# A change to a kernel

A Trainium2 kernel in Tile for eight cores. Each change is traced through the code before it is run; then its result is given, and at the end why.

## The inputs

From the reference program:

~~~python
kernel_name = 'mk_flamingo_gated_d1_seqx_r8_d6c229'
~~~

The reference program's inputs, by name, type and shape, before any split over the cores:

~~~text
x: bfloat16 [4, 256, 256]
ctx_2048: bfloat16 [4, 256, 256]
g_xattn: bfloat16 [1]
g_ffn: bfloat16 [1]
L0_ffn_gate_w: bfloat16 [8, 256]
L0_ffn_shared_gate_w: bfloat16 [1, 256]
L0_ffn_wg: bfloat16 [8, 176, 256]
L0_ffn_wu: bfloat16 [8, 176, 256]
L0_ffn_wd: bfloat16 [8, 256, 176]
L0_ffn_swg: bfloat16 [704, 256]
L0_ffn_swu: bfloat16 [704, 256]
L0_ffn_swd: bfloat16 [256, 704]
~~~

## The kernel

This version passes the check below.

~~~python
import concourse.tile as tile
from concourse import mybir
from concourse.masks import make_identity
from concourse.replica_groups import get_cc_xor_peer_info
A = mybir.AluOpType
F = mybir.ActivationFunctionType
X = mybir.AxisListType.X
BF = mybir.dt.bfloat16
FP = mybir.dt.float32
U16 = mybir.dt.uint16
U32 = mybir.dt.uint32
I32 = mybir.dt.int32
ET = mybir.EngineType
H = 256
I = 176
E = 8
NR = E * I
NH = 2112
NS = NH - NR
TOP = 1.5 * 2.0 ** 43
MAGIC = 24576.0
def input_shard_spec():
    return {
        "x": (("core_a", "core_b"), "hbm", None),
        "ctx_2048": (("core_a", "core_b"), None, None),
        "L0_ffn_wg": (("core_a", "core_b", "hbm"), None, None),
        "L0_ffn_wu": (("core_a", "core_b", "hbm"), None, None),
        "L0_ffn_wd": (None, ("core_a", "core_b", "hbm"), None),
        "L0_ffn_swd": (("core_a", "core_b", "hbm"), None),
    }
def kernel(tc, ins, outs):
    nc = tc.nc
    v, s, g, te, sp = nc.vector, nc.scalar, nc.gpsimd, nc.tensor, nc.sync
    with tc.sbuf_pool(name="sb", bufs=1) as p, tc.sbuf_pool(name="wk", bufs=2) as wk, \
            tc.psum_pool(name="ps", bufs=1) as pp, tc.psum_pool(name="ps2", bufs=2) as pp2, \
            tc.psum_pool(name="ps3", bufs=2) as pp3, \
            tc.manual_schedule(engines={ET.PE, ET.DVE, ET.Activation, ET.Pool, ET.SP}):
        xin = p.tile([128, H], BF, name="xin")
        cin = p.tile([128, 2, H], BF, name="cin")
        gg = p.tile([128, 2], BF, name="gg")
        gw = p.tile([16, H], BF, name="gw")
        SLOTS = {"A": (0, 3), "B": (3, 5)}
        wn = {(n, c): p.tile([128, b - a, H], BF, name="w%s%s" % (n, c)) for n in "gu" for c, (a, b) in SLOTS.items()}
        rem = p.tile([128, H], BF, name="rem")
        ow = p.tile([88, 2, 2, H], BF, name="ow")
        mw = p.tile([128, 2, 2, I], BF, name="mw")
        wR = p.tile([128, E, 4 * I], BF, name="wR")
        od = p.tile([32, NH], BF, name="od")
        md = p.tile([128, 17, 32], BF, name="md")
        wD = p.tile([128, 8, 17 * 32], BF, name="wD")
        every = p.tile([128, 7, H], BF, name="every")
        zero = p.tile([128, 512], BF, name="zero")
        ident = p.tile([128, 128], BF, name="ident")
        mhalf = p.tile([128, 1], FP, name="mhalf")
        ones = p.tile([4, 128], BF, name="ones")
        v.memset(zero[:], 0.0)
        v.memset(ones[:], 1.0)
        v.memset(mhalf[:], -0.5)
        v.memset(md[64:128, 16], 0.0)
        v.memset(every[:], 0.0)
        sp.dma_start(out=cin[:], in_=ins["ctx_2048"][:].flatten_outer_dims().rearrange("(n p) k -> p n k", p=128))
        s.dma_start(out=xin[:], in_=ins["x"][:].flatten_outer_dims())
        make_identity(nc, ident[:])
        g.dma_start(out=rem[0:64, :], in_=ins["L0_ffn_swg"][640:704, :])
        g.dma_start(out=rem[64:128, :], in_=ins["L0_ffn_swu"][640:704, :])
        g.dma_start(out=od[:, 0:NR].rearrange("h (e i) -> h e i", e=E), in_=ins["L0_ffn_wd"][:].rearrange("e h i -> h e i"))
        g.dma_start(out=od[:, NR:NH], in_=ins["L0_ffn_swd"][:])
        for i, n in enumerate("gu"):
            sp.dma_start(out=ow[:, i], in_=ins["L0_ffn_w" + n][:].flatten_outer_dims().rearrange("(a p) k -> p a k", p=88))
        for c, (a, b) in SLOTS.items():
            for n in "gu":
                sp.dma_start(out=wn[n, c][:], in_=ins["L0_ffn_sw" + n][0:640, :].rearrange("(p a) k -> p a k", a=5)[:, a:b])
        sp.dma_start(out=gg[:, 1:2], in_=ins["g_ffn"][:].partition_broadcast(128))
        with tc.collective(replica_groups=[list(range(8))], shared_outs=[wR[:], wD[:], every[:]], sems=3) as cc:
            def heat(n, w=512):
                for _ in range(n):
                    hot = pp2.tile([128, 512], FP, name="hot", tag="u", bufs=3)
                    te.matmul(hot[:, 0:w], zero[:, 0:128], zero[:, 0:w], start=True, stop=True)
            def copy32(eng, o, i):
                if eng is s:
                    s.copy(o.bitcast(FP), i.bitcast(FP))
                else:
                    v.tensor_copy(o.bitcast(U32), i.bitcast(U32))
            WN = {(n, c): 128 * (b - a) for n in "gu" for c, (a, b) in SLOTS.items()}
            WN["g", "B"] = 384
            wT = {k: p.tile([128, 2, w], BF, name="wT%s%s" % k) for k, w in WN.items()}
            def gu_pe(n, c):
                tp = pp3.tile([128, 2, 384], BF, name="tp", tag="wt")
                w = WN[n, c]
                for j in range(w // 128):
                    src = wn[n, c][:, j] if j < SLOTS[c][1] - SLOTS[c][0] else rem[:]
                    for k in range(2):
                        te.transpose(tp[:, k, j * 128:j * 128 + 128], src[:, k * 128:k * 128 + 128], ident[:])
                return tp
            def gu_cp(n, c, tp, eng=None):
                copy32(eng or s, wT[n, c][:], tp[:, :, 0:WN[n, c]])
            def gu_do(n, c, eng=None):
                gu_cp(n, c, gu_pe(n, c), eng)
            warm = p.tile([128, 1], FP, name="warm")
            s.activation(warm[:], mhalf[:], F.Silu)
            s.dma_start(out=gg[:, 0:1], in_=ins["g_xattn"][:].partition_broadcast(128))
            s.dma_start(out=gw[0:8, :], in_=ins["L0_ffn_gate_w"][:])
            s.dma_start(out=gw[8:9, :], in_=ins["L0_ffn_shared_gate_w"][:])
            heat(4)
            heat(1, 128)
            cTp = pp2.tile([128, 2, 256], BF, name="cTp", tag="g")
            for n in range(2):
                for k in range(2):
                    te.transpose(cTp[:, k, n * 128:n * 128 + 128], cin[:, n, k * 128:k * 128 + 128], ident[:])
            am4 = p.tile([128, 4], BF, name="am4")
            v.tensor_reduce(am4[:], cin[:].rearrange("p n (k c) -> p (n k) c", k=2), axis=X, op=A.max, apply_absolute_value=True)
            st = p.tile([128, 6], FP, name="st")
            mv = p.tile([128, 2], FP, name="mv")
            v.bn_stats(st[:], xin[:])
            heat(1, 128)
            amT = pp.tile([128, 128], BF, name="amT", tag="o")
            te.transpose(amT[0:4, :], am4[:], ident[:])
            v.bn_aggr(mv[:], st[:])
            ve = p.tile([128, 1], FP, name="ve")
            g.tensor_scalar(ve[:], in0=mv[:, 1:2], scalar1=1e-5, scalar2=None, op0=A.add)
            rstd = p.tile([128, 1], FP, name="rstd")
            g.tensor_tensor(rstd[:], in0=ve[:], in1=mhalf[:], op=A.pow)
            r4 = p.tile([128, 1], FP, name="r4")
            g.tensor_scalar(r4[:], in0=rstd[:], scalar1=448.0 / 1e-4, scalar2=None, op0=A.mult)
            d = p.tile([128, 2, 128], FP, name="d")
            amx = p.tile([4, 1], FP, name="amx")
            v.tensor_reduce(amx[:], amT[0:4, :], axis=X, op=A.max)
            v.tensor_scalar(d[:], in0=xin[:].rearrange("p (k c) -> p k c", k=2), scalar1=mv[:, 0:1], scalar2=None, op0=A.subtract)
            dg = p.tile([4, 4], BF, name="dg")
            v.tensor_scalar(dg[:], in0=ident[0:4, 0:4], scalar1=amx[:], scalar2=None, op0=A.mult)
            am = p.tile([128, 2], FP, name="am")
            v.tensor_reduce(am[:], d[:], axis=X, op=A.max, apply_absolute_value=True)
            heat(1, 256)
            tp_o = pp3.tile([128, 2, 2, I], BF, name="tp_o", tag="wt")
            for i in range(2):
                for a in range(2):
                    for k in range(2):
                        te.transpose(tp_o[:, k, i, a * 88:a * 88 + 88], ow[:, i, a, k * 128:k * 128 + 128], ident[0:88, 0:88])
            copy32(s, mw[:], tp_o[:])
            def share(i, every, mine):
                inc = cc.remote_dma_broadcast_einops(every, mine, remote_sem=cc.sems[i], repeat="R p f -> S p R f")
                cc.wait_inc(cc.sems[i], inc, acquire=[every])
            share(0, wR[:], mw[:].rearrange("p k n i -> p (k n i)"))
            heat(1, 256)
            bc = pp.tile([128, 4], FP, name="bc", tag="o")
            te.matmul(bc[:], ones[:], dg[:], start=True, stop=True)
            tg = p.tile([128, 2], FP, name="tg")
            s.activation(tg[:, 0:1], gg[:, 0:1], F.Tanh)
            sw = p.tile([128, 4], FP, name="sw")
            rw = p.tile([128, 4], FP, name="rw")
            ra = p.tile([128, 2], FP, name="ra")
            v.tensor_scalar(sw[:], in0=bc[:], scalar1=1e-6, scalar2=1.0 / 448.0, op0=A.max, op1=A.mult)
            v.reciprocal(ra[:], am[:])
            v.reciprocal(rw[:], sw[:])
            rq = p.tile([128, 2], FP, name="rq")
            v.tensor_scalar(rq[:], in0=ra[:], scalar1=448.0, scalar2=r4[:], op0=A.mult, op1=A.min)
            cy = p.tile([128, 512], FP, name="cy")
            cq = p.tile([128, 2, 256], BF, name="cq")
            cqf = cq[:].rearrange("p k n -> p (k n)")
            for k in range(2):
                for n in range(2):
                    o = k * 256 + n * 128
                    s.mul(cy[:, o:o + 128], cTp[:, k, n * 128:n * 128 + 128], rw[:, n * 2 + k:n * 2 + k + 1])
            y = p.tile([128, 256], FP, name="y")
            q = p.tile([128, 256], BF, name="q")
            df = d[:].rearrange("p a b -> p (a b)")
            for k in range(2):
                ks = slice(k * 128, k * 128 + 128)
                v.tensor_scalar(y[:, ks], in0=df[:, ks], scalar1=rq[:, k:k + 1], scalar2=None, op0=A.mult)
            heat(3, 256)
            gu_do("g", "A")
            gu_do("u", "A")
            yi, cyi = y[:].bitcast(I32), cy[:].bitcast(I32)
            def top(t):
                v.tensor_scalar(t, in0=t, scalar1=TOP, scalar2=TOP, op0=A.add, op1=A.subtract)
            def grid(o, i):
                v.tensor_scalar(o, in0=i, scalar1=MAGIC, scalar2=MAGIC, op0=A.add, op1=A.subtract)
            top(yi)
            top(cyi[:, 0:256])
            grid(q[:], y[:])
            top(cyi[:, 256:512])
            grid(cqf[:, 0:256], cy[:, 0:256])
            grid(cqf[:, 256:512], cy[:, 256:512])
            heat(1, 128)
            qTp = pp2.tile([128, 2, 128], BF, name="qTp", tag="g")
            for k in range(2):
                te.transpose(qTp[:, k], q[:, k * 128:k * 128 + 128], ident[:])
            qT = p.tile([128, 2, 128], BF, name="qT")
            copy32(s, qT[:], qTp[:])
            tp_Bg = gu_pe("g", "B")
            tp_Bu = gu_pe("u", "B")
            gu_cp("g", "B", tp_Bg)
            safe = p.tile([128, 2], FP, name="safe")
            g.tensor_scalar(safe[:], in0=am[:], scalar1=rstd[:], scalar2=1e-4, op0=A.mult, op1=A.max)
            sg = p.tile([128, 4], FP, name="sg")
            g.tensor_scalar(sg[:], in0=sw[:], scalar1=tg[:, 0:1], scalar2=1.0 / 448.0, op0=A.mult, op1=A.mult)
            al = p.tile([128, 2, 2], FP, name="al")
            for k in range(2):
                g.tensor_scalar(al[:, :, k], in0=sg[:].rearrange("p (n k) -> p n k", n=2)[:, :, k], scalar1=safe[:, k:k + 1], scalar2=None, op0=A.mult)
            P0 = pp2.tile([128, 256], FP, name="P0", tag="u", bufs=3)
            P1 = pp2.tile([128, 256], FP, name="P1", tag="u", bufs=3)
            for k, o in enumerate((P0, P1)):
                te.matmul(o[:], qT[:, k], cq[:, k], start=True, stop=True)
            x1 = p.tile([128, H], FP, name="x1")
            t1 = p.tile([128, H], FP, name="t1")
            s1 = p.tile([128, 1], FP, name="s1")
            for n in range(2):
                ns = slice(n * 128, n * 128 + 128)
                s.mul(t1[:, ns], P0[:, ns], al[:, n, 0:1])
                v.scalar_tensor_tensor(x1[:, ns], in0=P1[:, ns], scalar=al[:, n, 1:2], in1=xin[:, ns], op0=A.mult, op1=A.add)
            v.scalar_tensor_tensor(x1[:], in0=x1[:], scalar=1.0, in1=t1[:], op0=A.mult, op1=A.add, accum_out=s1[:])
            tp_d = pp3.tile([128, 17, 32], BF, name="tp_d", tag="wt")
            for t in range(17):
                if t < 11:
                    w = od[:, t * 128:t * 128 + 128]
                elif t < 16:
                    w = od[:, NR:NR + 640].rearrange("h (q a) -> h a q", a=5)[:, t - 11]
                else:
                    w = od[:, NR + 640:NH]
                te.transpose(tp_d[0:64 if t == 16 else 128, t], w, ident[0:32, 0:32])
            gwTp = pp.tile([128, 2, 16], BF, name="gwTp", tag="o")
            for k in range(2):
                te.transpose(gwTp[:, k, 0:9], gw[0:9, k * 128:k * 128 + 128], ident[0:9, 0:9])
            gu_cp("u", "B", tp_Bu)
            copy32(s, md[:, 0:16], tp_d[:, 0:16])
            copy32(s, md[0:64, 16], tp_d[0:64, 16])
            share(1, wD[:], md[:].rearrange("p t c -> p (t c)"))
            d2 = p.tile([128, 4, 128], BF, name="d2")
            d2h = d2[:, 0:2].rearrange("p a b -> p (a b)")
            d2l = d2[:, 2:4].rearrange("p a b -> p (a b)")
            dful = p.tile([128, H], FP, name="dful")
            v.tensor_scalar(d2h, in0=x1[:], scalar1=float(H), scalar2=s1[:], op0=A.mult, op1=A.subtract)
            v.tensor_scalar(dful[:], in0=x1[:], scalar1=float(H), scalar2=s1[:], op0=A.mult, op1=A.subtract)
            sq = p.tile([128, H], BF, name="sq")
            ssq = p.tile([128, 1], FP, name="ssq")
            ve2 = p.tile([128, 1], FP, name="ve2")
            rs2 = p.tile([128, 1], FP, name="rs2")
            rs2h = p.tile([128, 1], FP, name="rs2h")
            s.activation(sq[:], x1[:], F.Square, bias=s1[:], scale=-float(H), accum_out=ssq[:])
            dTp = pp2.tile([128, 4, 128], BF, name="dTp", tag="g")
            dT = p.tile([128, 4, 128], BF, name="dT")
            for j in range(2):
                te.transpose(dTp[:, j], d2[:, j], ident[:])
            v.tensor_tensor(d2l, in0=dful[:], in1=d2h, op=A.subtract)
            g.tensor_scalar(ve2[:], in0=ssq[:], scalar1=1.0 / H, scalar2=1e-5 * H * H, op0=A.mult, op1=A.add)
            g.tensor_tensor(rs2[:], in0=ve2[:], in1=mhalf[:], op=A.pow)
            g.tensor_scalar(rs2h[:], in0=rs2[:], scalar1=0.5, scalar2=None, op0=A.mult)
            copy32(s, dT[:, 0:2], dTp[:, 0:2])
            gwT = p.tile([128, 2, 16], BF, name="gwT")
            v.tensor_scalar(gwT[:, :, 0:9], in0=gwTp[:, :, 0:9], scalar1=0.5, scalar2=None, op0=A.mult)
            def d_low():
                for j in range(2, 4):
                    te.transpose(dTp[:, j], d2[:, j], ident[:])
                copy32(v, dT[:, 2:4], dTp[:, 2:4])
            SW = {"A": 384, "B": 320, 0: 352, 1: 352, 2: 352, 3: 352}
            def gate_up(c, after=()):
                gp = pp2.tile([128, 384], FP, name="gp", tag="g")
                up = pp2.tile([128, 384], FP, name="up", tag="u", bufs=3)
                for o, n in ((gp, "g"), (up, "u")):
                    for k in range(2):
                        if c in ("A", "B"):
                            w = SW[c] if n == "g" else min(SW[c], WN[n, c])
                            te.matmul(o[:, 0:w], dT[:, k], wT[n, c][:, k, 0:w], start=(k == 0), stop=(k == 1))
                        else:
                            w0 = (2 * k + "gu".index(n)) * I
                            te.matmul(o[:, 0:2 * I].rearrange("t (e i) -> t e i", e=2), dT[:, k], wR[:, 2 * c:2 * c + 2, w0:w0 + I],
                                      start=(k == 0), stop=(k == 1))
                        for hook in [f for at, f in after if at == (n, k)]:
                            hook()
                return gp, up
            def silu(c):
                sl[c] = wk.tile([128, 384], BF, name="sl", bufs=3)
                s.activation(sl[c][:, 0:SW[c]], gu[c][0][:, 0:SW[c]], F.Silu, scale=rs2[:])
            lgp = pp.tile([128, 16], FP, name="lgp", tag="o")
            def logits():
                for j in range(4):
                    te.matmul(lgp[:, 0:9], dT[:, j], gwT[:, j % 2, 0:9], start=(j == 0), stop=(j == 3))
            gu, sl = {}, {}
            gu["A"] = gate_up("A", [(("g", 0), d_low), (("u", 0), logits)])
            silu("A")
            gu["B"] = gate_up("B")
            for k in range(2):
                te.matmul(gu["B"][1][:, 256:320], dT[:, k], wT["g", "B"][:, k, 320:384], start=(k == 0), stop=(k == 1))
            th = p.tile([128, 9], FP, name="th")
            cr = p.tile([128, E], FP, name="cr")
            cr8 = p.tile([128, 1], FP, name="cr8")
            lg = p.tile([128, 9], FP, name="lg")
            v.tensor_scalar(lg[:], in0=lgp[:, 0:9], scalar1=rs2[:], scalar2=None, op0=A.mult)
            s.activation(th[:, 8:9], lg[:, 8:9], F.Tanh)
            mx = p.tile([128, 8], FP, name="mx")
            v.max(mx[:], lg[:, 0:8])
            nb = p.tile([128, 1], FP, name="nb")
            v.tensor_scalar(nb[:], in0=mx[:, 0:1], scalar1=-1.0, scalar2=None, op0=A.mult)
            v.tensor_scalar(cr8[:], in0=th[:, 8:9], scalar1=1.0, scalar2=rs2h[:], op0=A.add, op1=A.mult)
            s.activation(th[:, 0:8], lg[:, 0:8], F.Tanh, bias=nb[:])
            silu("B")
            h = p.tile([128, 17, 128], BF, name="h")
            HT = {"A": (11, 14), "B": (14, 17), 0: (0, 2), 1: (2, 5), 2: (5, 8), 3: (8, 11)}
            hf = h[:].rearrange("t a q -> t (a q)")
            def glu_s(c):
                h0 = HT[c][0] * 128
                v.scalar_tensor_tensor(hf[:, h0:h0 + SW[c]], in0=gu[c][1][:, 0:SW[c]], scalar=cr8[:], in1=sl[c][:, 0:SW[c]],
                                       op0=A.mult, op1=A.mult)
            mk = p.tile([128, 8], FP, name="mk")
            v.tensor_scalar(mk[:], in0=lg[:, 0:8], scalar1=mx[:, 3:4], scalar2=None, op0=A.is_ge)
            glu_s("A")
            den = p.tile([128, 8], FP, name="den")
            v.tensor_scalar(den[:], in0=th[:, 0:8], scalar1=-1.0, scalar2=1.0, op0=A.mult, op1=A.add)
            ex = p.tile([128, 8], FP, name="ex")
            v.scalar_tensor_tensor(ex[:], in0=th[:, 0:8], scalar=1.0, in1=mk[:], op0=A.add, op1=A.mult)
            v.reciprocal(den[:], den[:])
            sm = p.tile([128, 1], FP, name="sm")
            v.scalar_tensor_tensor(ex[:], in0=ex[:], scalar=1.0, in1=den[:], op0=A.mult, op1=A.mult, accum_out=sm[:])
            glu_s("B")
            v.reciprocal(sm[:], sm[:])
            v.tensor_scalar(cr[:], in0=ex[:], scalar1=sm[:], scalar2=rs2[:], op0=A.mult, op1=A.mult)
            def glu(c):
                for e in (2 * c, 2 * c + 1):
                    es = slice(e % 2 * I, e % 2 * I + I)
                    v.scalar_tensor_tensor(hf[:, e * I:e * I + I], in0=gu[c][1][:, es], scalar=cr[:, e:e + 1], in1=sl[c][:, es], op0=A.mult, op1=A.mult)
            hT = {}
            def h_t(c, eng):
                hp = pp3.tile([128, 4, 128], BF, name="hp", tag="wt")
                t0, t1 = HT[c]
                for t in range(t0, t1):
                    w = 64 if t == 16 else 128
                    te.transpose(hp[0:w, t - t0], h[:, t, 0:w], ident[:])
                hT[c] = wk.tile([128, 3, 128], BF, name="hT", bufs=3)
                n = min(t1, 16) - t0
                copy32(eng, hT[c][:, 0:n], hp[:, 0:n])
                if c == "B":
                    copy32(eng, hT[c][0:64, n], hp[0:64, n])
            out_p = pp.tile([128, H], FP, name="out_p", tag="o")
            def down(c):
                t0, t1 = HT[c]
                for t in range(t0, t1):
                    w = 64 if t == 16 else 128
                    te.matmul(out_p[:].rearrange("t (r c) -> t r c", r=8), hT[c][0:w, t - t0], wD[0:w, :, t * 32:t * 32 + 32],
                              start=(t == 11), stop=(t == 10))
            gu[0] = gate_up(0)
            silu(0)
            gu[1] = gate_up(1)
            silu(1)
            h_t("A", s)
            glu(0)
            gu[2] = gate_up(2)
            silu(2)
            h_t("B", s)
            glu(1)
            down("A")
            gu[3] = gate_up(3)
            silu(3)
            s.activation(tg[:, 1:2], gg[:, 1:2], F.Tanh)
            h_t(0, s)
            glu(2)
            down("B")
            h_t(1, s)
            glu(3)
            down(0)
            h_t(2, s)
            down(1)
            h_t(3, s)
            down(2)
            down(3)
            mine = p.tile([128, H], BF, name="mine")
            v.scalar_tensor_tensor(mine[:], in0=out_p[:], scalar=tg[:, 1:2], in1=x1[:], op0=A.mult, op1=A.add)
            o_rows = outs[0].rearrange("b (g p) c -> p (b g) c", p=128)
            sp.dma_start(out=o_rows[:, 0], in_=mine[:])
            for arm in tc.SwitchCoreId([ET.Pool]):
                rank = arm.logical % 8
                if rank:
                    peer = get_cc_xor_peer_info(arm.logical, rank, node_id_4=arm.node_id_4)
                    cc.remote_dma(every[:, rank - 1], mine[:], remote_sem=cc.sems[2], pid=peer.peer_pid,
                                  routing_id=peer.peer_routing_id, dma_engine_mask=peer.peer_dma_mask)
                else:
                    engines = [get_cc_xor_peer_info(arm.logical + r, r, node_id_4=arm.node_id_4).peer_dma_mask.bit_count() for r in range(1, 8)]
                    cc.wait_inc(cc.sems[2], sum(engines), acquire=[every[:]])
            sp.dma_start(out=o_rows[:, 1:8], in_=every[:])
~~~

## The check

Each version is built for the chip and then run in the instruction-level simulator with its race detector on. The run must end, and the outputs must be finite and agree with the reference within bounds. A version can fail by a data race, a semaphore race, a deadlock, NaN or inf, wrong values, a read of memory that it has not written, or a refusal by the build. The simulator fills memory that was never written with NaN and refuses most reads of bytes that still belong to an earlier tile. Tile gives a tile its slot at its first write; tiles of one tag take their slots in the order in which the code first writes them, while other ready work may be reordered; a deadlock over slots is found when the kernel is built. The race detector takes semaphore waits and drains, with what follows from them, as order. Queue order serves between TensorE's matmuls and transposes, except in the row-tile case below; on another engine it does not order a compute instruction's write after an earlier compute instruction's read, whatever the distance. It also counts as data races, when nothing orders them, two engines on one PSUM bank and 32-partition quadrant, reads included; two matmuls from different row tiles of one tiling mode into one bank and quadrant; and two Pool instructions in which different Q7 cores both read or both write the same 16 partitions, the cores being counted from each operand's start partition. A wait on an engine's compute instruction covers its earlier compute instructions. Most reads of SBUF or PSUM bytes last written under another tensor's name are refused, padding included.

## Change 1, to the kernel above

~~~diff
--- before.py
+++ after.py
@@ -48,16 +48,20 @@
         od = p.tile([32, NH], BF, name="od")
         md = p.tile([128, 17, 32], BF, name="md")
         wD = p.tile([128, 8, 17 * 32], BF, name="wD")
+        h = p.tile([128, 17, 128], BF, name="h")
         every = p.tile([128, 7, H], BF, name="every")
         zero = p.tile([128, 512], BF, name="zero")
         ident = p.tile([128, 128], BF, name="ident")
         mhalf = p.tile([128, 1], FP, name="mhalf")
+        phalf = p.tile([128, 1], FP, name="phalf")
         ones = p.tile([4, 128], BF, name="ones")
         v.memset(zero[:], 0.0)
         v.memset(ones[:], 1.0)
         v.memset(mhalf[:], -0.5)
+        v.memset(phalf[:], 0.5)
         v.memset(md[64:128, 16], 0.0)
         v.memset(every[:], 0.0)
+        v.memset(h[:, 16, 64:128], 0.0)
         sp.dma_start(out=cin[:], in_=ins["ctx_2048"][:].flatten_outer_dims().rearrange("(n p) k -> p n k", p=128))
         s.dma_start(out=xin[:], in_=ins["x"][:].flatten_outer_dims())
         make_identity(nc, ident[:])
@@ -117,19 +121,21 @@
             te.transpose(amT[0:4, :], am4[:], ident[:])
             v.bn_aggr(mv[:], st[:])
             ve = p.tile([128, 1], FP, name="ve")
-            g.tensor_scalar(ve[:], in0=mv[:, 1:2], scalar1=1e-5, scalar2=None, op0=A.add)
+            g.tensor_scalar(ve[:], in0=mv[:, 1:2], scalar1=1e-5, scalar2=1e-8, op0=A.add, op1=A.mult)
+            sd = p.tile([128, 1], FP, name="sd")
+            g.tensor_tensor(sd[:], in0=ve[:], in1=phalf[:], op=A.pow)
             rstd = p.tile([128, 1], FP, name="rstd")
             g.tensor_tensor(rstd[:], in0=ve[:], in1=mhalf[:], op=A.pow)
-            r4 = p.tile([128, 1], FP, name="r4")
-            g.tensor_scalar(r4[:], in0=rstd[:], scalar1=448.0 / 1e-4, scalar2=None, op0=A.mult)
             d = p.tile([128, 2, 128], FP, name="d")
             amx = p.tile([4, 1], FP, name="amx")
             v.tensor_reduce(amx[:], amT[0:4, :], axis=X, op=A.max)
-            v.tensor_scalar(d[:], in0=xin[:].rearrange("p (k c) -> p k c", k=2), scalar1=mv[:, 0:1], scalar2=None, op0=A.subtract)
+            s.activation(d[:].rearrange("p k c -> p (k c)"), xin[:], F.Identity, bias=mv[:, 0:1], scale=-1.0)
             dg = p.tile([4, 4], BF, name="dg")
             v.tensor_scalar(dg[:], in0=ident[0:4, 0:4], scalar1=amx[:], scalar2=None, op0=A.mult)
             am = p.tile([128, 2], FP, name="am")
             v.tensor_reduce(am[:], d[:], axis=X, op=A.max, apply_absolute_value=True)
+            bc = pp.tile([128, 4], FP, name="bc", tag="o")
+            te.matmul(bc[:], ones[:], dg[:], start=True, stop=True)
             heat(1, 256)
             tp_o = pp3.tile([128, 2, 2, I], BF, name="tp_o", tag="wt")
             for i in range(2):
@@ -142,18 +148,15 @@
                 cc.wait_inc(cc.sems[i], inc, acquire=[every])
             share(0, wR[:], mw[:].rearrange("p k n i -> p (k n i)"))
             heat(1, 256)
-            bc = pp.tile([128, 4], FP, name="bc", tag="o")
-            te.matmul(bc[:], ones[:], dg[:], start=True, stop=True)
             tg = p.tile([128, 2], FP, name="tg")
-            s.activation(tg[:, 0:1], gg[:, 0:1], F.Tanh)
             sw = p.tile([128, 4], FP, name="sw")
             rw = p.tile([128, 4], FP, name="rw")
-            ra = p.tile([128, 2], FP, name="ra")
+            sf = p.tile([128, 2], FP, name="sf")
+            rq = p.tile([128, 2], FP, name="rq")
             v.tensor_scalar(sw[:], in0=bc[:], scalar1=1e-6, scalar2=1.0 / 448.0, op0=A.max, op1=A.mult)
-            v.reciprocal(ra[:], am[:])
+            v.tensor_scalar(sf[:], in0=am[:], scalar1=sd[:], scalar2=-1.0 / 448.0, op0=A.max, op1=A.mult)
             v.reciprocal(rw[:], sw[:])
-            rq = p.tile([128, 2], FP, name="rq")
-            v.tensor_scalar(rq[:], in0=ra[:], scalar1=448.0, scalar2=r4[:], op0=A.mult, op1=A.min)
+            v.reciprocal(rq[:], sf[:])
             cy = p.tile([128, 512], FP, name="cy")
             cq = p.tile([128, 2, 256], BF, name="cq")
             cqf = cq[:].rearrange("p k n -> p (k n)")
@@ -161,6 +164,7 @@
                 for n in range(2):
                     o = k * 256 + n * 128
                     s.mul(cy[:, o:o + 128], cTp[:, k, n * 128:n * 128 + 128], rw[:, n * 2 + k:n * 2 + k + 1])
+            s.activation(tg[:, 0:1], gg[:, 0:1], F.Tanh)
             y = p.tile([128, 256], FP, name="y")
             q = p.tile([128, 256], BF, name="q")
             df = d[:].rearrange("p a b -> p (a b)")
@@ -191,9 +195,9 @@
             tp_Bu = gu_pe("u", "B")
             gu_cp("g", "B", tp_Bg)
             safe = p.tile([128, 2], FP, name="safe")
-            g.tensor_scalar(safe[:], in0=am[:], scalar1=rstd[:], scalar2=1e-4, op0=A.mult, op1=A.max)
+            g.tensor_scalar(safe[:], in0=sf[:], scalar1=rstd[:], scalar2=-1e-4, op0=A.mult, op1=A.mult)
             sg = p.tile([128, 4], FP, name="sg")
-            g.tensor_scalar(sg[:], in0=sw[:], scalar1=tg[:, 0:1], scalar2=1.0 / 448.0, op0=A.mult, op1=A.mult)
+            g.tensor_scalar(sg[:], in0=sw[:], scalar1=tg[:, 0:1], scalar2=None, op0=A.mult)
             al = p.tile([128, 2, 2], FP, name="al")
             for k in range(2):
                 g.tensor_scalar(al[:, :, k], in0=sg[:].rearrange("p (n k) -> p n k", n=2)[:, :, k], scalar1=safe[:, k:k + 1], scalar2=None, op0=A.mult)
@@ -201,14 +205,17 @@
             P1 = pp2.tile([128, 256], FP, name="P1", tag="u", bufs=3)
             for k, o in enumerate((P0, P1)):
                 te.matmul(o[:], qT[:, k], cq[:, k], start=True, stop=True)
-            x1 = p.tile([128, H], FP, name="x1")
+            xa = p.tile([128, H], FP, name="xa")
             t1 = p.tile([128, H], FP, name="t1")
-            s1 = p.tile([128, 1], FP, name="s1")
+            sa = p.tile([128, 4], FP, name="sa")
+            sam = p.tile([128, 4], FP, name="sam")
+            mu = p.tile([128, 1], FP, name="mu")
             for n in range(2):
                 ns = slice(n * 128, n * 128 + 128)
-                s.mul(t1[:, ns], P0[:, ns], al[:, n, 0:1])
-                v.scalar_tensor_tensor(x1[:, ns], in0=P1[:, ns], scalar=al[:, n, 1:2], in1=xin[:, ns], op0=A.mult, op1=A.add)
-            v.scalar_tensor_tensor(x1[:], in0=x1[:], scalar=1.0, in1=t1[:], op0=A.mult, op1=A.add, accum_out=s1[:])
+                s.activation(t1[:, ns], P0[:, ns], F.Copy, scale=al[:, n, 0:1], accum_out=sa[:, n:n + 1])
+                v.scalar_tensor_tensor(xa[:, ns], in0=P1[:, ns], scalar=al[:, n, 1:2], in1=xin[:, ns], op0=A.mult, op1=A.add, accum_out=sa[:, 2 + n:3 + n])
+            v.tensor_scalar(sam[:], in0=sa[:], scalar1=1.0 / H, scalar2=0.0, op0=A.mult, op1=A.add, accum_out=mu[:])
+            x1 = p.tile([128, H], FP, name="x1")
             tp_d = pp3.tile([128, 17, 32], BF, name="tp_d", tag="wt")
             for t in range(17):
                 if t < 11:
@@ -229,23 +236,24 @@
             d2h = d2[:, 0:2].rearrange("p a b -> p (a b)")
             d2l = d2[:, 2:4].rearrange("p a b -> p (a b)")
             dful = p.tile([128, H], FP, name="dful")
-            v.tensor_scalar(d2h, in0=x1[:], scalar1=float(H), scalar2=s1[:], op0=A.mult, op1=A.subtract)
-            v.tensor_scalar(dful[:], in0=x1[:], scalar1=float(H), scalar2=s1[:], op0=A.mult, op1=A.subtract)
+            for o, ks in ((d2[:, 0], slice(0, 128)), (d2[:, 1], slice(128, 256)), (dful[:], slice(0, 256))):
+                v.scalar_tensor_tensor(o, in0=xa[:, ks], scalar=mu[:], in1=t1[:, ks], op0=A.subtract, op1=A.add)
             sq = p.tile([128, H], BF, name="sq")
             ssq = p.tile([128, 1], FP, name="ssq")
             ve2 = p.tile([128, 1], FP, name="ve2")
             rs2 = p.tile([128, 1], FP, name="rs2")
             rs2h = p.tile([128, 1], FP, name="rs2h")
-            s.activation(sq[:], x1[:], F.Square, bias=s1[:], scale=-float(H), accum_out=ssq[:])
             dTp = pp2.tile([128, 4, 128], BF, name="dTp", tag="g")
             dT = p.tile([128, 4, 128], BF, name="dT")
             for j in range(2):
                 te.transpose(dTp[:, j], d2[:, j], ident[:])
             v.tensor_tensor(d2l, in0=dful[:], in1=d2h, op=A.subtract)
-            g.tensor_scalar(ve2[:], in0=ssq[:], scalar1=1.0 / H, scalar2=1e-5 * H * H, op0=A.mult, op1=A.add)
+            g.tensor_scalar(ve2[:], in0=ssq[:], scalar1=1.0 / H, scalar2=1e-5, op0=A.mult, op1=A.add)
             g.tensor_tensor(rs2[:], in0=ve2[:], in1=mhalf[:], op=A.pow)
             g.tensor_scalar(rs2h[:], in0=rs2[:], scalar1=0.5, scalar2=None, op0=A.mult)
+            g.tensor_tensor(x1[:], in0=xa[:], in1=t1[:], op=A.add)
             copy32(s, dT[:, 0:2], dTp[:, 0:2])
+            s.activation(sq[:], dful[:], F.Square, accum_out=ssq[:])
             gwT = p.tile([128, 2, 16], BF, name="gwT")
             v.tensor_scalar(gwT[:, :, 0:9], in0=gwTp[:, :, 0:9], scalar1=0.5, scalar2=None, op0=A.mult)
             def d_low():
@@ -294,7 +302,6 @@
             v.tensor_scalar(cr8[:], in0=th[:, 8:9], scalar1=1.0, scalar2=rs2h[:], op0=A.add, op1=A.mult)
             s.activation(th[:, 0:8], lg[:, 0:8], F.Tanh, bias=nb[:])
             silu("B")
-            h = p.tile([128, 17, 128], BF, name="h")
             HT = {"A": (11, 14), "B": (14, 17), 0: (0, 2), 1: (2, 5), 2: (5, 8), 3: (8, 11)}
             hf = h[:].rearrange("t a q -> t (a q)")
             def glu_s(c):
@@ -323,19 +330,14 @@
                 hp = pp3.tile([128, 4, 128], BF, name="hp", tag="wt")
                 t0, t1 = HT[c]
                 for t in range(t0, t1):
-                    w = 64 if t == 16 else 128
-                    te.transpose(hp[0:w, t - t0], h[:, t, 0:w], ident[:])
-                hT[c] = wk.tile([128, 3, 128], BF, name="hT", bufs=3)
-                n = min(t1, 16) - t0
-                copy32(eng, hT[c][:, 0:n], hp[:, 0:n])
-                if c == "B":
-                    copy32(eng, hT[c][0:64, n], hp[0:64, n])
+                    te.transpose(hp[:, t - t0], h[:, t], ident[:])
+                hT[c] = wk.tile([128, 3, 128], BF, name="hT", bufs=4)
+                copy32(eng, hT[c][:, 0:t1 - t0], hp[:, 0:t1 - t0])
             out_p = pp.tile([128, H], FP, name="out_p", tag="o")
             def down(c):
                 t0, t1 = HT[c]
                 for t in range(t0, t1):
-                    w = 64 if t == 16 else 128
-                    te.matmul(out_p[:].rearrange("t (r c) -> t r c", r=8), hT[c][0:w, t - t0], wD[0:w, :, t * 32:t * 32 + 32],
+                    te.matmul(out_p[:].rearrange("t (r c) -> t r c", r=8), hT[c][:, t - t0], wD[:, :, t * 32:t * 32 + 32],
                               start=(t == 11), stop=(t == 10))
             gu[0] = gate_up(0)
             silu(0)
@@ -358,8 +360,8 @@
             glu(3)
             down(0)
             h_t(2, s)
+            h_t(3, s)
             down(1)
-            h_t(3, s)
             down(2)
             down(3)
             mine = p.tile([128, H], BF, name="mine")
~~~

### Trace

1. Hunks in order.
 - Allocation: `h` [128, 17, 128] BF moves to the front; new `phalf`; memsets of `phalf` and `h[:, 16, 64:128]`.
 - LayerNorm: `ve` gains a factor 1e-8, `sd` is new, `r4` goes, `d` moves to ScalarE as `F.Identity` with `scale=-1.0`; `bc` and its matmul move up (tag "o", one slot).
 - Scales: `ra` goes, `sf` is new, `rq` becomes a reciprocal; the first Tanh into `tg` moves below the `s.mul` loop.
 - `safe` and `sg` take new constants.
 - Residual: `x1` split into `xa` and `t1`, sums into `sa`, `sam`, `mu`.
 - Second norm: `d2`, `dful` from `scalar_tensor_tensor`; the `ssq` activation moves; `ve2` constant changes; `x1` formed on Pool.
 - Old `h` allocation deleted.
 - `h_t`/`down`: full 128 rows, `hT` bufs 3 to 4.
 - `h_t(3, s)` moves ahead of `down(1)`.

2. `h` padding. Does the full-width transpose `h[:, t]` read unwritten bytes at t = 16? `glu_s("B")` starts at 14*128 = 1792 and writes 320 columns, to 2112; tile 16 begins at 2048, so its columns 0:64 are covered. Columns 64:128 come from `v.memset(h[:, 16, 64:128], 0.0)`, under the same tile name. Closed.

3. `down` at full rows. `wD[:, :, 512:544]` rows 64:128 come from `md[64:128, 16]`, zeroed by memset and sent by `share(1, ...)`. The `hT` rows 64:128 for t = 16 are zeros transposed. Zero times zero adds nothing. Closed by `v.memset(md[64:128, 16], 0.0)`.

4. First norm arithmetic. `ve` = (var+1e-5)*1e-8, so `sd` = 1e-4*sqrt(var+1e-5) and `rstd` = 1e4/sqrt(var+1e-5). `d` = mean - x. `sf` = -max(am, sd)/448, hence `rq` is negative and `d*rq` = (x-mean)*448/max(am, sd). The former scale was min(448/am, 448*rstd/1e-4), the same quantity. `safe` = sf*rstd*(-1e-4) = max(am, sd)/(448*sqrt(var+1e-5)), which carries the 1/448 that `sg` drops. The signs and factors agree.

5. Operands there. `ve`, `sd`, `rstd`, `safe` on Pool are SBUF tiles, as the Trainium skill's PSUM page requires for GpSimd. `F.Identity` reads `mv[:, 0:1]` as bias, written by `bn_aggr` before. `phalf` is memset at the top. Closed.

6. `bc` placement. Tag "o" first writes go amT, bc, gwTp, lgp, out_p, as before. PE now waits at `bc` for `dg`; VectorE reaches `dg` after `amx`, which needs only the `amT` transpose already issued. ScalarE's `d` needs `mv`, produced before `amx`. `bc` also needs amT's slot, freed by `amx`. No cycle.

7. Residual. `sa` columns 0, 1 are sums of `t1` halves (ScalarE), columns 2, 3 of `xa` halves (VectorE). All four are written before `sam`. `mu` = sum/256; with scalar2 0.0 and op1 add, the sum is the same whether op1 is taken elementwise or as the reduction. Then `(xa - mu) + t1` = x1 - mean, unscaled, which agrees with `scalar2=1e-5` in `ve2` and `1/H` on `ssq`. The accumulator targets are FP. The values agree on paper.

8. Who writes `ssq` before its first read? The new order of the lines is:
 `ssq = p.tile([128, 1], FP, name="ssq")`
 `g.tensor_scalar(ve2[:], in0=ssq[:], scalar1=1.0 / H, ...)`
 `g.tensor_tensor(rs2[:], ...)`
 `g.tensor_scalar(rs2h[:], ...)`
 `g.tensor_tensor(x1[:], ...)`
 `copy32(s, dT[:, 0:2], dTp[:, 0:2])`
 `s.activation(sq[:], dful[:], F.Square, accum_out=ssq[:])`.
 The removed activation used to stand above the `ve2` line; the replacement stands below it. Is there another writer of `ssq`? A search of the printed code finds none: the only producer is that one `accum_out`.

9. Could the scheduling mend it? Dependences are traced in the order the code issues instructions, so the `ve2` read has no earlier write to wait on; the later activation becomes a write after that read, ordered behind it. The Pool instruction therefore is meant to read `ssq` before ScalarE fills it, on every schedule. `ssq` is a once-used tile with bufs=1 and no slot before its first write, so the read finds a tile that holds nothing. If bytes were reached, they would be unwritten (NaN) or another tile's. Either way this is a read of never-written memory, and it precedes any spread of NaN through `rs2` to `silu`, `lg` and `cr`.

10. Remaining neighbours. `x1` on Pool reads `xa` and `t1`, both SBUF and written; its reader is `mine`, later. `dful` is written before `d2l` and before the moved Square. `d2[:, 0]` and `d2[:, 1]` are both written before their transposes.

11. `hT` with 4 slots: first writes A, B, 0, 1, 2, 3. Tile 2 takes A's slot after `down("A")`, tile 3 takes B's after `down("B")`, both issued earlier than `h_t(2, s)` and `h_t(3, s)`. The "wt" `hp` slots are freed by the `copy32` on ScalarE, ahead in its queue. No cycle from the move of `h_t(3, s)`. Space growth is a few KiB.

12. Weighing: the arithmetic, padding, slots and PE order close. The one fault is certain on every schedule: `ve2` reads `ssq` ahead of its only write. The forecast is a refusal for a read of memory never written, ahead of any NaN in an output.

Verdict before the run: it reads memory that it has not written, or goes out of bounds (chance of passing: 3 in 100).

### Result

The version read memory that it had not written, or went out of bounds.

~~~text
concourse.bass_interp.WorkerFailure: Worker process crashed during simulation: 1 (exit code 1), 3 (exit code 1), 4 (exit code 1), 6 (exit code 1), 8 (exit code 1)
Worker 1 raised RuntimeError: Attempt to read data for sbuf tensor ssq_348 (id: 65) accessed memory that's uninitialized
(The other workers' errors are in this exception's `raised`, and on stderr.)
~~~

## Trying a fix

Steps 8 and 9 hold: `ssq_348` in the message of worker 1 is the tile `ssq`, read by the Pool line for `ve2`. A repair must trace the Square first; moving the Pool block below it keeps ScalarE's new order of `copy32` before Square.

~~~diff
--- before.py
+++ after.py
@@ -249,10 +249,10 @@
                 te.transpose(dTp[:, j], d2[:, j], ident[:])
             v.tensor_tensor(d2l, in0=dful[:], in1=d2h, op=A.subtract)
+            copy32(s, dT[:, 0:2], dTp[:, 0:2])
+            s.activation(sq[:], dful[:], F.Square, accum_out=ssq[:])
             g.tensor_scalar(ve2[:], in0=ssq[:], scalar1=1.0 / H, scalar2=1e-5, op0=A.mult, op1=A.add)
             g.tensor_tensor(rs2[:], in0=ve2[:], in1=mhalf[:], op=A.pow)
             g.tensor_scalar(rs2h[:], in0=rs2[:], scalar1=0.5, scalar2=None, op0=A.mult)
             g.tensor_tensor(x1[:], in0=xa[:], in1=t1[:], op=A.add)
-            copy32(s, dT[:, 0:2], dTp[:, 0:2])
-            s.activation(sq[:], dful[:], F.Square, accum_out=ssq[:])
             gwT = p.tile([128, 2, 16], BF, name="gwT")
             v.tensor_scalar(gwT[:, :, 0:9], in0=gwTp[:, :, 0:9], scalar1=0.5, scalar2=None, op0=A.mult)
~~~

The Pool read of `ssq` now follows its only write and waits for it. Both `dful` and the transposes into `dTp` come earlier, so ScalarE's two lines close no cycle, and no space is added. The remaining risk lies in later code that the first run may not have reached: the accumulated sum `mu` and the full-row `down`. Each closes on paper, so a pass is likely. Chance of passing: 88 in 100.

The patched version passed the check.

The pass confirms that `ssq` is now written before it is read; the patched version was not run on a chip. The patch cures the fault and gives up nothing of the change; the Square alone could also have moved above `ve2`. The forecast lists `mu` under "later code", but `accum_out=mu[:]` stands above the `ve2` line. The Pool add into `x1` still stands behind `rs2h`.

## Why change 1 failed

The rule that decides the case is that Tile draws dependences from earlier accesses in code order, so a read traced before the only write has nothing to wait for. The check's text states that a read of unwritten memory fails. Before the change, the Square stood above the `ve2` line and gave that read its write.

A chip would be harmed too (not run): `ve2`, `rs2` and all that scales by them, `silu`, `lg`, `cr8` and `cr`, would be computed from whatever `ssq` held before, since Pool's read does not wait for the sum of squares and the Square is ordered behind that read.

The trace in hindsight. The forecast before the first run was right, by the right cause. Step 8 decided it by listing the moved lines in order and finding one writer of `ssq`; step 9 closed the way out through scheduling.

The patched version keeps the changed scale arithmetic, the padding of `h`, the `hT` slots and the earlier `h_t(3, s)`, so its pass settles the doubts of steps 2 to 7, 10 and 11 for the simulator, though for the whole and not hunk by hunk. Step 7 left open how `op1` combines with `accum_out`; the pass shows that the values agree in the simulator, not which of the two readings holds. Step 11 put growth at a few KiB without a sum; by the printed tiles it is just under 2 KiB per partition, mostly `xa` and the fourth `hT` slot.

To carry over. When a change moves an instruction that writes a tile, by `accum_out` or as its main output, check that every reader of the value still stands below it in the code, since Tile orders a read only after writes already traced.
